# A change to a kernel

A Trainium2 kernel in raw Bass. Each change is traced through the code before it is run; then its result is given, and at the end why.

## The inputs

From the reference program:

~~~python
kernel_name = 'mk_gnn_ffn_d1_gnn_r8_2cc276'
~~~

The reference program's inputs, by name, type and shape:

~~~text
x: float32 [6250, 256]
src: int32 [100000]
dst: int32 [100000]
L0_gnn_W: float32 [256, 256]
L0_gnn_a_left: float32 [8, 32]
L0_gnn_a_right: float32 [8, 32]
L0_ffn_W_gat: float32 [256, 16]
L0_ffn_att_src: float32 [4, 4]
L0_ffn_att_dst: float32 [4, 4]
L0_ffn_b_gat: float32 [16]
L0_ffn_ln_gamma: float32 [16]
L0_ffn_ln_beta: float32 [16]
L0_ffn_W1: float32 [4, 256, 512]
L0_ffn_b1: float32 [4, 512]
L0_ffn_W2: float32 [4, 512, 256]
L0_ffn_b2: float32 [4, 256]
L0_ffn_edge_index: int32 [2, 131072]
~~~

## The kernel

This version passes the check below. Parts that the changes do not touch are left out, as marked.

~~~python
import concourse.bass as bass
from concourse import mybir
from contextlib import ExitStack
P = 128
N_NODES, D = 6250, 256
TILES = -(-N_NODES // P)
LAST_ROWS = N_NODES - (TILES - 1) * P
NODES_PAD = TILES * P
SLOT = 256
CHUNKS = SLOT // P
SPI = 8
HALF = SPI // 2
# ... lines 13 to 16 left out
G_EDGES, F_EDGES = 100000, 131072
G_CHUNK_ROWS = -(-G_EDGES // SLOT)
G_ITERS = -(-(G_CHUNK_ROWS + TILES - 1) // SPI)
G_SLOTS = G_ITERS * SPI
# ... lines 21 to 23 left out
F_SLOTS = F_ITERS * SPI
assert F_SLOTS >= (F_EDGES + TILES * (SLOT - 1)) // SLOT
ALL_SLOTS = G_SLOTS + F_SLOTS
G_BLOCKS, F_BLOCKS = -(-G_SLOTS // P), -(-F_SLOTS // P)
EPP = F_EDGES // P
SC_HALF = -(-EPP // (2 * G_ITERS))
SC_COLS = 2 * SC_HALF * G_ITERS
LIST_LEN = F_BLOCKS * P * SLOT
TRASH = LIST_LEN
LIST_ALL = LIST_LEN + SC_COLS * P
SRC_BITS = 13
SRC_SPAN = 1 << SRC_BITS
# ... lines 36 to 50 left out
GNN = Gat(G_HEADS, G_CH, 0, G_ITERS)
FFN = Gat(F_HEADS, F_CH, G_ITERS, F_ITERS)
def build(nc, x, src, dst, g_w, a_left, a_right, w_gat, att_src, att_dst, b_gat, ln_gamma, ln_beta,
          w1, b1, w2, b2, edge_index, out, dbg=None):
    f32, bf16, i32 = mybir.dt.float32, mybir.dt.bfloat16, mybir.dt.int32
    ALU, ACT, AX = mybir.AluOpType, mybir.ActivationFunctionType, mybir.AxisListType
    ctx = ExitStack()
    with ctx:
# ... lines 59 to 62 left out
        def sem(name):
            return ctx.enter_context(nc.semaphore(name))
# ... lines 65 to 71 left out
        X = sb("X", [P, TILES, D])
# ... lines 73 to 77 left out
        ROW = sb("ROW", [P, P])
# ... lines 79 to 81 left out
        IDF = sb("IDF", [P, P])
        IDB = sb("IDB", [P, P], bf16)
        ONES = sb("ONES", [P, P])
# ... lines 85 to 95 left out
        TB = sb("TB", [P, 2, 2 * G_HEADS])
# ... lines 97 to 128 left out
        CNT = sb("CNT", [P, TILES])
        CNT2 = sb("CNT2", [P, TILES])
        Q = sb("Q", [P, TILES])
        QI = sb("QI", [P, TILES], i32)
        THR = sb("THR", [P, TILES])
        BASE = sb("BASE", [P, TILES])
        SLOT0 = sb("SLOT0", [P, TILES + 1])
        NSL = sb("NSL", [P, TILES])
        ZERO = sb("ZERO", [P, TILES])
        TCOL = sb("TCOL", [P, G_BLOCKS + F_BLOCKS])
# ... lines 139 to 142 left out
        sizes = [2 * ALL_SLOTS, 2 * ALL_SLOTS, SC_COLS, SC_COLS, SPI * CHUNKS * GNN.W, 4 * SLOT, SLOT, 4 * SLOT, SLOT,
                 2 * CHUNKS * GNN.A]
        LOOP = sb("LOOP", [P, sum(sizes)])
        at = [sum(sizes[:k]) for k in range(len(sizes) + 1)]
        part = [LOOP[:, at[k]:at[k + 1]] for k in range(len(sizes))]
        IDX = part[0].bitcast(i32).rearrange("p (g k) -> p g k", k=CHUNKS)
        DL = part[1].rearrange("p (g k) -> p g k", k=CHUNKS)
        POS = part[2].bitcast(i32)
        REC = part[3].bitcast(i32)
        R = part[4].rearrange("p (s k w) -> p s k w", s=SPI, k=CHUNKS)
        SF = part[5].rearrange("p (s k n) -> p s k n", s=4, k=CHUNKS)
        NE = part[6].bitcast(bf16).rearrange("p (s k n) -> p s k n", s=2, k=CHUNKS)
        ST = part[7].rearrange("p (s k n) -> p s k n", s=4, k=CHUNKS)
        ELT = part[8].bitcast(bf16)[0:3 * G_HEADS].rearrange("p (s k n) -> p s k n", s=2, k=CHUNKS)
        MSG = part[9].rearrange("p (s k a) -> p s k a", s=2, k=CHUNKS)
        HP = HALF * G_HEADS
        DT = S16A[:, :, :].rearrange("p t c -> p (t c)")[0:HP, 0:SLOT]
        NF = S16A[:, :, :].rearrange("p t c -> p (t c)")[0:HP, SLOT:2 * SLOT + 1]
        PEN = S16B[:, :, :].rearrange("p t c -> p (t c)")[0:HP, 0:SLOT + 1]
        SCN = S16B[:, :, :].rearrange("p t c -> p (t c)")[0:HP, SLOT + 1:2 * SLOT + 1]
        LAST = ELR[:, :, :].rearrange("p t c -> p (t c)")[0:HP, 0:SLOT]
        UB = HF[:, :, :].rearrange("p t c -> p (t c)")[:, 0:2 * CHUNKS * HALF * 2 * G_HEADS] \
# ... lines 165 to 172 left out
        assert w_at[-1] <= at[-1]
        W1S = LOOP[:, w_at[0]:w_at[1]].rearrange("p (e k n) -> p e k n", e=EXPERTS, k=2)
        W2S = LOOP[:, w_at[1]:w_at[2]].rearrange("p (e f n) -> p e f n", e=EXPERTS, f=FB)
        HH = LOOP[:, w_at[2]:w_at[3]].rearrange("p (f n) -> p f n", f=FB)
        OUTS = LOOP[:, w_at[3]:w_at[4]].rearrange("p (j n) -> p j n", n=D)
        B2R = LOOP[:, w_at[4]:w_at[5]].rearrange("p (e n) -> p e n", e=EXPERTS)
        assert 8 * EPP <= (TILES - 1) * D
# ... lines 180 to 192 stand in the diff
        OP = pb("OP", [P, 512])
        s_x = sem("s_x"); s_w = sem("s_w"); s_pad = sem("s_pad"); s_padt = sem("s_padt")
        s_ge = sem("s_ge"); s_fe = sem("s_fe"); s_rows = sem("s_rows"); s_fill = sem("s_fill"); s_fillt = sem("s_fillt")
        s_fw = sem("s_fw"); s_ew = sem("s_ew"); s_c = sem("s_c"); s_iota = sem("s_iota")
        dv = sem("dv")
        s_wt = sem("s_wt"); s_pe = sem("s_pe"); s_act = sem("s_act")
        s_cidx = sem("s_cidx"); s_lrow = sem("s_lrow"); s_flist = sem("s_flist"); s_lf = sem("s_lf"); s_ltr = sem("s_ltr"); s_lcp = sem("s_lcp")
        s_xn = sem("s_xn"); s_pt = sem("s_pt"); s_xt = sem("s_xt"); s_pj = sem("s_pj"); s_ev = sem("s_ev"); s_stg = sem("s_stg")
        s_stat = sem("s_stat"); s_hist = sem("s_hist"); s_rk = sem("s_rk")
        s_tdma = [sem(f"s_tdma{r}") for r in range(2)]
        s_td2 = sem("s_td2"); s_ready = sem("s_ready")
        s_stage = [sem(f"s_stage{h}") for h in range(2)]
        s_sc = [sem(f"s_sc{h}") for h in range(2)]
        s_row = [sem(f"s_row{s}") for s in range(SPI)]
        s_tick = sem("s_tick")
        s_sf = sem("s_sf"); s_ne = sem("s_ne"); s_tr = sem("s_tr"); s_elt = sem("s_elt"); s_stc = sem("s_stc")
        s_mask = sem("s_mask"); s_red = sem("s_red"); s_b2 = sem("s_b2"); s_b3 = sem("s_b3"); s_b4 = sem("s_b4")
        s_er = sem("s_er"); s_dlt = sem("s_dlt"); s_mset = sem("s_mset"); s_alpha = sem("s_alpha")
        s_gat = sem("s_gat"); s_c1 = sem("s_c1"); s_c2 = sem("s_c2"); s_c3 = sem("s_c3"); s_lg = sem("s_lg")
        s_wexp = sem("s_wexp"); s_msg = sem("s_msg"); s_out = sem("s_out"); s_e1 = sem("s_e1"); s_acc = sem("s_acc")
# ... lines 213 to 219 stand in the diff
        def wait(eng, semaphore, value):
            if not (isinstance(value, int) and value < 1):
                eng.wait_ge(semaphore, value)
        def span(first, last):
            return range(-2 if first else 0, SPI + (2 if last else 0))
        def staged(gat, i):
            return 64 * i + 64 if gat is GNN else 64 * G_ITERS + 32 * (i - G_ITERS) + 32
        def has(slot, first, last):
# ... lines 228 to 233 left out
        def _(sp):
            with nc.allow_non_contiguous_dma("small rows"):
                XL = 8
                for j in range(0, TILES - 1, XL):
                    sp.dma_start(X[:, j:j + XL, :], x_full[:, j:j + XL, :]).then_inc(s_x, 16)
# ... lines 239 to 244 stand in the diff
                        sp.dma_start(ACOL[:, b, c:c + 1],
                                     a.rearrange("h (c one) -> (h c) one", one=1)[b * P:(b + 1) * P, :]).then_inc(s_w, 16)
                for rows, a in ((src_rows, src), (dst_rows, dst)):
                    flat = rows.rearrange("a b -> (a b)")
# ... lines 249 to 265 left out
                def table_rows(i, r):
                    sp.wait_ge(s_stg, 2 * i + r + 1)
                    sp.dma_start(g_table[bass.ds(256 * i + P * r, P), 0:D], STG[:, r, 0:D]).then_inc(s_tdma[r], 16)
                with sp.Fori(0, TILES // 2) as i:
                    for r in range(2):
# ... lines 271 to 278 stand in the diff
                def stage(gat, i, h):
                    if gat is GNN:
                        if not (isinstance(i, int) and i == 0):
                            sp.wait_ge(s_sc[h], 16 * SC_HALF * i)
                        sp.dma_start(POSB[:, h, :], POS[:, bass.ds((2 * i + h) * SC_HALF, SC_HALF)]).then_inc(s_stage[h], 16)
                        sp.dma_start(RECB[:, h, :], REC[:, bass.ds((2 * i + h) * SC_HALF, SC_HALF)]).then_inc(s_stage[h], 16)
                    if not (isinstance(i, int) and i == 0):
# ... lines 286 to 288 left out
                    sp.dma_start(IDXB[:, h, :, :], IDX[:, bass.ds(SPI * i + HALF * h, HALF), :]).then_inc(s_stage[h], 16)
                    sp.dma_start(DLB[:, h, :, :], DL[:, bass.ds(SPI * i + HALF * h, HALF), :]).then_inc(s_stage[h], 16)
                sp.wait_ge(s_lcp, 1)
                for j in range(0, TILES - 1, XL):
                    sp.dma_start(X[:, j:j + XL, :], x_full[:, j:j + XL, :]).then_inc(s_x2, 16)
                for gat in (GNN, FFN):
                    if gat is FFN:
                        sp.wait_ge(s_sc[0], 16 * SC_HALF * G_ITERS)
                        sp.wait_ge(s_sc[1], 16 * SC_HALF * G_ITERS)
                        for b in range(F_BLOCKS):
                            if b:
                                sp.wait_ge(s_lf, G_BLOCKS + b)
# ... lines 301 to 315 left out
                with sp.Fori(0, TILES // 4) as i:
                    sp.wait_ge(s_add[EXPERTS - 1], 4 * i + 4)
                    sp.dma_start(out[bass.ds(i * 4 * P, 4 * P), :].rearrange("(j p) d -> p j d", p=P), OUTS).then_inc(s_st, 16)
                sp.wait_ge(s_add[EXPERTS - 1], TILES)
                sp.dma_start(out[(TILES - 1) * P:N_NODES, :], OUTS[0:LAST_ROWS, 0, :]).then_inc(s_st, 16)
                sp.wait_ge(s_st, 16 * (TILES // 4 + 1))
        @block.gpsimd
        def _(pool):
            pool.iota(ROWI[:, :], pattern=[[1, P]], base=0, channel_multiplier=0).then_inc(s_iota, 1)
            pool.iota(COLI[:, :], pattern=[[0, 1]], base=0, channel_multiplier=1).then_inc(s_iota, 1)
            pool.iota(POS[:, EPP:SC_COLS], pattern=[[1, SC_COLS - EPP]], base=TRASH + F_EDGES,
                      channel_multiplier=SC_COLS - EPP).then_inc(s_iota, 1)
            pool.memset(REC[:, EPP:SC_COLS], 0).then_inc(s_iota, 1)
# ... lines 329 to 332 left out
            pool.memset(FILL, P * SRC_SPAN).then_inc(s_fillt, 1)
            pool.wait_ge(s_pad, 64)
            pool.wait_ge(s_cidx, 1)
            for b in range(G_BLOCKS):
                if b:
                    pool.wait_ge(s_lf, b)
                for k, rows in enumerate((src_rows, dst_rows)):
                    pool.indirect_dma_start(out=LI[:, k, :], out_offset=None, in_=rows,
                                            in_offset=bass.IndirectOffsetOnAxis(ap=CIDX[:, b:b + 1], axis=0)).then_inc(s_lrow, 16)
            def half(gat, i, h):
                table = g_table if gat is GNN else f_table
                for pair in range(2):
# ... lines 345 to 350 left out
                    pool.tensor_tensor(TICK[:, 0:1], TICK[:, 1:2], TICK[:, 2:3], ALU.add).then_inc(s_tick, 1)
                    for s in range(first, first + HALF // 2):
                        for k in range(CHUNKS):
                            pool.indirect_dma_start(out=R[:, h * HALF + s, k, 0:gat.W], out_offset=None, in_=table,
                                                    in_offset=bass.IndirectOffsetOnAxis(ap=IDXB[:, h, s, k:k + 1], axis=0)
                                                    ).then_inc(s_row[h * HALF + s], 16)
                    for c in range(pair * SC_HALF // 2, (pair + 1) * SC_HALF // 2 if gat is GNN else 0):
# ... lines 358 to 364 stand in the diff
                    pool.wait_ge(s_tdma[0], 16 * (TILES // 2 + 1))
                    pool.wait_ge(s_tdma[1], 16 * (TILES // 2))
                pool.wait_ge(s_ready, 16 * (k + 1))
                for h in range(2):
                    half(gat, gat.i0, h)
                with pool.Fori(gat.i0 + 1, gat.i1) as i:
# ... lines 371 to 373 left out
        def _(act):
# ... lines 375 to 381 left out
                        act.activation(IDX[:, g0:g0 + w, k], TR[0][:, k * P:k * P + w], ACT.Copy)
                        act.activation(DL[:, g0:g0 + w, k], TR[1][:, k * P:k * P + w], ACT.Copy)
                    act.activation(TROW[0:1, g0:g0 + w], GP[0:1, 0:w], ACT.Copy).then_inc(s_act, 1)
# ... lines 385 to 401 stand in the diff
                    g = n0 + s
                    if gat is GNN and s % HALF == HALF - 1 and has(s + 1, first, last):
                        n = 2 * it + (s + 1) // HALF
                        act.wait_ge(s_t1, n + 1)
                        wait(act, s_nf, n)
                        act.activation(DT, XP[0:HP, 0, SLOT:2 * SLOT], ACT.Copy).then_inc(s_dt, 1)
                    if has(s - 1, first, last):
                        act.wait_ge(s_lg, g)
                        wait(act, s_out, g - 2)
                        act.activation(MSG[:, (s - 1) % 2, :, 0:gat.A].rearrange("p k (h c) -> p k h c", c=C + 1)[:, :, :, C],
                                       LG[:, (s - 1) % 2, :, 0:H], ACT.Exp).then_inc(s_wexp, 1)
                    if gat is GNN and s % HALF == HALF - 1 and has(s + 1, first, last):
                        n = 2 * it + (s + 1) // HALF
                        act.wait_ge(s_t2, n + 1)
                        wait(act, s_u, 4 * (n - 1))
# ... lines 417 to 419 left out
                    if has(s + 2, first, last):
# ... lines 421 to 431 left out
                        wait(act, s_gat, g - 1)
# ... lines 433 to 438 left out
                    if has(s, first, last):
                        act.wait_ge(s_dlt, g + 1)
                        wait(act, s_acc, g - 3)
                        act.activation(AL[:, s % 4, 0:H], DLT[:, s % 2, 0:H], ACT.Exp).then_inc(s_alpha, 1)
                    if gat is GNN and s % HALF == HALF - 2 and has(s + 2, first, last):
                        n, h = 2 * it + (s + 2) // HALF, (s + 2) // HALF % 2
                        wait(act, s_t1, n)
# ... lines 446 to 450 left out
                        act.activation(DH, DLB[:, h, :, :].rearrange("p s k -> p k s").unsqueeze(3).to_broadcast([P, CHUNKS, HALF, H]),
                                       ACT.Copy).then_inc(s_eh, 1)
            act.wait_ge(s_wt, 1)
            for b in range(2):
                act.activation(WA[:, b, 0:D], bank(b, D), ACT.Copy)
# ... lines 456 to 467 stand in the diff
                steps(GNN, i, False, False)
# ... lines 469 to 480 stand in the diff
            steps(FFN, FFN.i1 - 1, False, True)
            rstd(2)
            act.wait_ge(s_var, 4)
            act.activation(S4[:, 1, :, :], S4[:, 0, :, :], ACT.Exp).then_inc(s_sd, 1)
            act.wait_ge(s_wt, 2)
            act.activation(B1C[:, :], GP[:, 0:EXPERTS * FB], ACT.Copy).then_inc(s_act, 1)
            act.wait_ge(s_act, 2 + G_BLOCKS + F_BLOCKS + 1)
# ... lines 488 to 501 left out
        def _(pe):
            pe.wait_ge(s_w, 80)
            pe.wait_ge(s_rows, 1)
            for kb in range(2):
                for ob in range(2):
                    pe.transpose(XP[:, kb, ob * P:(ob + 1) * P], WSB[:, ob, kb * P:(kb + 1) * P], IDF[:, :])
                for ob in range(2):
# ... lines 509 to 516 stand in the diff
                    pe.wait_ge(s_lf, n + 1)
                    if n:
                        pe.wait_ge(s_act, 2 + n)
                    for k in range(CHUNKS):
# ... lines 521 to 543 stand in the diff
                    g, q = n0 + s, s % 2
                    pe.wait_ge(s_sf, g + 1)
                    if s % HALF == HALF - 1:
                        pe.sem_inc(s_dlb[s // HALF % 2], 32)
                    wait(pe, s_stc, g - 1)
# ... lines 549 to 556 left out
                    for k in range(CHUNKS):
                        if gat is GNN:
                            last = pe.transpose(TR[q][:, k * P:(k + 1) * P], SF[:, s % 4, k, :], IDF[:, :])
                        else:
                            last = pe.transpose(TR[q][:, k * 64:(k + 1) * 64].bitcast(bf16), NE[:, q, k, :], IDB[:, :])
                    last.then_inc(s_tr, 1)
                def masked_logits(s):
# ... lines 564 to 568 left out
                    for k in range(CHUNKS):
# ... lines 570 to 572 left out
                        for h in range(HB):
                            last = pe.matmul(o[:, h, :], SEL2[0:3 * H, h, :], ELT[0:3 * H, q, k, :],
                                             start=False, stop=(h == HB - 1))
                    last.then_inc(s_mask, 1)
                def rows_of_logits(s):
                    n, h = 2 * it + s // HALF, s // HALF % 2
                    pe.wait_ge(s_eh, n + 1)
                    wait(pe, s_scan, n)
                    wait(pe, s_dt, n)
                    for k in range(CHUNKS):
                        pe.transpose(XP[0:HP, 0, k * P:(k + 1) * P], EH[:, k, :, :].rearrange("p s h -> p (s h)"), IDF[:, :])
                    for k in range(CHUNKS):
                        last = pe.transpose(XP[0:HP, 0, SLOT + k * P:SLOT + (k + 1) * P],
                                            DH[:, k, :, :].rearrange("p s h -> p (s h)"), IDF[:, :])
                    last.then_inc(s_t1, 1)
                def maxima_back(s):
# ... lines 589 to 591 left out
                    for k in range(CHUNKS):
                        o = XP[:, 1, k * 64:(k + 1) * 64].rearrange("p (s v) -> p s v", s=HALF)
                        pe.matmul(o[:, :, 0:H], LAST[:, k * P:(k + 1) * P], IDF[0:HP, 0:HP], start=True, stop=True, skip_group_check=True)
                        last = pe.matmul(o[:, :, H:2 * H], PEN[:, 1 + k * P:1 + (k + 1) * P], IDF[0:HP, 0:HP], start=True, stop=True, skip_group_check=True)
                    last.then_inc(s_t2, 1)
                def maxima(s):
# ... lines 598 to 600 left out
                    wait(pe, s_b2, g - 1)
                    for k in range(CHUNKS):
                        last = pe.matmul(XP[:, 2 + s % 2, 0:2 * H], SF[:, s % 4, k, :], UB[:, s // HALF % 2, k, s % HALF, :],
                                         start=(k == 0), stop=(k == CHUNKS - 1))
                    last.then_inc(s_u, 1)
                def at_edges(s):
# ... lines 607 to 610 left out
                    wait(pe, s_c3, g)
                    for k in range(CHUNKS):
                        last = pe.matmul(GP[:, k * 2 * H:(k + 1) * 2 * H], ST[:, s % 4, k, :], TB[:, q, 0:2 * H],
                                         start=True, stop=True, skip_group_check=True)
                    last.then_inc(s_gat, 1)
                def sums(s):
                    g = n0 + s
                    pe.wait_ge(s_msg, g + 1)
                    wait(pe, s_acc, g)
                    for k in range(CHUNKS):
                        last = pe.matmul(OP[:, 0:gat.A], SF[:, s % 4, k, :], MSG[:, s % 2, k, 0:gat.A],
                                         start=(k == 0), stop=(k == CHUNKS - 1))
                    last.then_inc(s_out, 1)
                for s in span(first, last_):
# ... lines 625 to 628 left out
                    if gat is GNN and s % HALF == HALF - 1 and has(s + 1, first, last_):
                        maxima_back(s + 1)
                    if gat is GNN and has(s + 1, first, last_):
                        maxima(s + 1)
                    if has(s + 2, first, last_):
                        selection_t(s + 2)
                    if gat is GNN and s % HALF == HALF - 2 and has(s + 2, first, last_):
# ... lines 636 to 662 stand in the diff
            steps(FFN, FFN.i1 - 1, False, True)
            pe.wait_ge(s_fw, 16 * 7)
            pe.wait_ge(s_acc, ALL_SLOTS)
            pe.transpose(GP[:, 0:EXPERTS * FB], B1R[:, :], IDF[0:16, 0:16]).then_inc(s_wt, 1)
            pe.wait_ge(s_ew, 16 * 9)
            XTA = ACC[:, :, :, :].rearrange("p t h c -> p (t h c)")[:, 0:2 * NODES_PAD].rearrange("p (k n) -> p k n", k=2)
            def expert(i, cols):
                start0 = isinstance(i, int) and i == 0
                for e in range(EXPERTS):
                    for f in range(FB):
# ... lines 673 to 675 left out
                        for k in range(2):
                            last = pe.matmul(XP[:, f, 0:cols], W1S[:, e, k, f * P:(f + 1) * P],
                                             XTA[:, k, bass.ds(i * 4 * P, cols)], start=(k == 0), stop=(k == 1))
                        last.then_inc(s_h1, 1)
# ... lines 680 to 684 left out
                    for j in range(cols // P):
                        for f in range(FB):
                            last = pe.matmul((TR[0], TR[1], GP, OP)[j][:, 0:D], HH[:, f, j * P:(j + 1) * P], W2S[:, e, f, :],
                                             start=(f == 0), stop=(f == FB - 1))
                    last.then_inc(s_y, 1)
            pe.wait_ge(s_act, 2 + G_BLOCKS + F_BLOCKS + 1)
# ... lines 691 to 695 left out
        def _(dve):
            chain = [0]
            def link(ins):
                chain[0] += 1
                ins.then_inc(dv, 1)
                dve.wait_ge(dv, chain[0])
            def layer_stats(k):
# ... lines 703 to 705 left out
                link(dve.tensor_tensor(MEAN[:, :], STAT[:, :, 1], STAT[:, :, 4], ALU.add))
                link(dve.tensor_scalar(MEAN[:, :], MEAN[:, :], 0.5, None, ALU.mult))
                link(dve.tensor_tensor(VAR[:, :], STAT[:, :, 1], STAT[:, :, 4], ALU.subtract))
                link(dve.tensor_tensor(VAR[:, :], VAR[:, :], VAR[:, :], ALU.mult))
                link(dve.tensor_scalar(VAR[:, :], VAR[:, :], 0.25, LN_EPS, ALU.mult, ALU.add))
                link(dve.tensor_tensor(RSTD[:, :], STAT[:, :, 2], STAT[:, :, 5], ALU.add))
                link(dve.tensor_scalar(RSTD[:, :], RSTD[:, :], 1.0 / D, None, ALU.mult))
                link(dve.tensor_tensor(VAR[:, :], VAR[:, :], RSTD[:, :], ALU.add))
# ... lines 714 to 725 stand in the diff
                t = 2 * i + r
                tau = (TILES if phase else 0) + t
                ps = (GP, OP)[r]
                if phase == 0:
                    dve.wait_ge(s_stg, tau + 1)
                    dve.tensor_scalar(ACC[:, bass.ds(t, 1), :, 0:G_CH].squeeze(1),
                                      STG[:, r, 0:D].rearrange("p (h c) -> p h c", h=G_HEADS), 1.0, None, ALU.mult)
                    dve.tensor_scalar(ELR[:, bass.ds(t, 1), :].squeeze(1), STG[:, r, D:D + 2 * G_HEADS], 1.0, None, ALU.mult).then_inc(s_ev, 1)
                else:
# ... lines 735 to 753 stand in the diff
                dve.tensor_copy(et[:, :, 0:H], el)
                link(dve.tensor_copy(spl[:, :, 0:H], el))
                link(dve.tensor_tensor(t1, el, spl[:, :, 0:H], ALU.subtract))
                link(dve.tensor_copy(spl[:, :, H:2 * H], t1))
                link(dve.tensor_tensor(t2, t1, spl[:, :, H:2 * H], ALU.subtract))
                link(dve.tensor_copy(spl[:, :, 2 * H:3 * H], t2))
                dve.tensor_copy(em[:, :, 0:H], er)
                link(dve.tensor_tensor(t1, el, er, ALU.add))
                link(dve.scalar_tensor_tensor(em[:, :, H:2 * H], t1, SLOPE, t1, ALU.mult, ALU.max))
            def slot_tiles(first, blocks, qcols):
                for b in range(blocks):
                    link(dve.tensor_scalar(SCOL[:, :], COL[:, :], float(P * b), None, ALU.add))
                    link(dve.tensor_scalar(JUNK[:, 0:TILES - 1], qcols, SCOL[:, 0:1], None, ALU.is_le, ALU.add,
                                           accum_out=TCOL[:, first + b:first + b + 1]))
# ... lines 768 to 771 left out
            dve.wait_ge(s_iota, 4)
# ... lines 773 to 783 left out
            for sel, H in ((SEL, G_HEADS), (SEL2, F_HEADS)):
                link(dve.tensor_reduce(JUNK[0:3 * H, 0:H], IDF[0:3 * H, 0:3 * H].rearrange("p (j h) -> p h j", h=H), AX.X, ALU.add))
                link(dve.tensor_copy(sel[:, :, :], JUNK[0:3 * H, 0:H].unsqueeze(2).to_broadcast([3 * H, H, P])))
# ... lines 787 to 789 left out
            link(dve.tensor_reduce(JUNK[:, 0:HPB], IDF[:, :].rearrange("p (h c) -> p h c", c=G_CH), AX.X, ALU.add))
            for b in range(2):
                for c in range(2):
                    o = c * G_HEADS + b * HPB
# ... lines 794 to 813 stand in the diff
            slot_tiles(0, G_BLOCKS, Q[:, 1:TILES])
            dve.sem_inc(s_cidx, 1)
            for b in range(G_BLOCKS):
                dve.wait_ge(s_lrow, 32 * (b + 1))
                if b:
                    dve.wait_ge(s_ltr, b)
                link(dve.tensor_scalar(SCOL[:, :], TCOL[:, b:b + 1], float(P), None, ALU.mult))
# ... lines 821 to 843 stand in the diff
            link(dve.tensor_copy(NSL[:, :], QI[:, :]))
            link(dve.memset(ZERO[:, :], 0.0))
# ... lines 846 to 865 stand in the diff
            def tile_of(slot):
                return dve.value_load(TROW[0:1, bass.ds(slot, 1)], min_val=0, max_val=TILES - 1)
            def steps(gat, it, first, last_):
# ... lines 869 to 871 left out
                def er(s):
                    return em[:, bass.ds(tiles[s], 1), 0:H].squeeze(1)
# ... lines 874 to 879 left out
                base = 0 if gat is GNN else G_SLOTS
                def scan(s, stage):
# ... lines 882 to 884 left out
                    if stage == 0:
                        dve.wait_ge(s_dt, n + 1)
                        wait(dve, s_t2, n)
                        dve.tensor_tensor(NF[:, 1:SLOT], DT[:, 1:SLOT], DT[:, 0:SLOT - 1], ALU.not_equal).then_inc(s_nf, 1)
                    elif stage == 1:
                        dve.wait_ge(s_nf, n + 1)
                        dve.tensor_scalar(PEN, NF, -BIG, None, ALU.mult).then_inc(s_pen, 1)
                    elif stage == 2:
                        dve.wait_ge(s_pen, n + 1)
                        dve.tensor_tensor_scan(SCN, PEN[:, 0:SLOT], XP[0:HP, 0, 0:SLOT], -BIG, ALU.add, ALU.max).then_inc(s_scan, 1)
                    else:
                        dve.wait_ge(s_scan, n + 1)
                        dve.tensor_tensor(LAST, SCN, NF[:, 1:SLOT + 1], ALU.mult).then_inc(s_last, 1)
                for s in span(first, last_):
# ... lines 899 to 902 left out
                    if has_b and gat is FFN:
                        dve.wait_ge(s_mask, g + 1 - base)
# ... lines 905 to 1098 left out
~~~

## The check

Each version is built for the chip and then run in the instruction-level simulator with its race detector on. The run must end, and the outputs must be finite and agree with the reference within bounds. A version can fail by a data race, a semaphore race, a deadlock, NaN or inf, wrong values, a read of memory that it has not written, or a refusal by the build. The simulator fills memory that was never written with NaN and refuses most reads of bytes that still belong to an earlier tile.

## Change 1, to the kernel above

~~~diff
--- before.py
+++ after.py
@@ -180,13 +180,18 @@
         xflat = X[:, :, :].rearrange("p t d -> p (t d)")
         def edges_at(k):
             return xflat[:, k * EPP:(k + 1) * EPP]
-        fdst, fsrc, ftmi = (edges_at(k).bitcast(i32) for k in (0, 1, 7))
-        ftile, fmask, fscan, fpos, ftmp = (edges_at(k) for k in (2, 3, 4, 5, 6))
+        fsrc, ftrash = (edges_at(k).bitcast(i32) for k in (0, 1))
+        fmask, fval, fscan = ([edges_at(k), edges_at(k + 1)] for k in (2, 4, 6))
         HR, HW = 125, G_EDGES // 125
         gdst = part[4][:, 0:HW].bitcast(i32)
         gdstf = part[4][:, HW:2 * HW]
         gjunk = part[4][:, 2 * HW:3 * HW]
         FILL = part[4][:, 3 * HW:3 * HW + LIST_LEN // P // 2].bitcast(i32)
+        FT0 = 3 * HW + LIST_LEN // P // 2
+        assert FT0 + EPP <= sizes[4] and EPP <= sizes[7] and EPP <= sizes[2]
+        fdst = part[7][:, 0:EPP].bitcast(i32)
+        ftile = part[4][:, FT0:FT0 + EPP]
+        fjunk = part[2][:, 0:EPP]
         XP = pb("XP", [P, 4, 512])
         TR = [pb(f"TR{r}", [P, 512]) for r in range(2)]
         GP = pb("GP", [P, 512])
@@ -213,7 +218,7 @@
         s_h1 = sem("s_h1"); s_hh = sem("s_hh"); s_y = sem("s_y"); s_o1 = sem("s_o1"); s_o2 = sem("s_o2")
         s_t1 = sem("s_t1"); s_dlb = [sem(f"s_dlb{h}") for h in range(2)]; s_b1 = sem("s_b1"); s_eh = sem("s_eh"); s_dt = sem("s_dt"); s_nf = sem("s_nf"); s_pen = sem("s_pen"); s_scan = sem("s_scan")
         s_last = sem("s_last"); s_t2 = sem("s_t2"); s_ub = sem("s_ub"); s_u = sem("s_u")
-        s_st = sem("s_st"); s_var = sem("s_var"); s_sd = sem("s_sd"); s_x2 = sem("s_x2"); s_fpos = sem("s_fpos")
+        s_st = sem("s_st"); s_var = sem("s_var"); s_sd = sem("s_sd"); s_x2 = sem("s_x2"); s_fmask = sem("s_fmask"); s_fscan = sem("s_fscan"); s_fval = sem("s_fval"); s_fsum = sem("s_fsum"); s_fd = sem("s_fd")
         s_bias = [sem(f"s_bias{e}") for e in range(EXPERTS)]
         s_add = [sem(f"s_add{e}") for e in range(EXPERTS)]
         block = ctx.enter_context(nc.Block())
@@ -239,6 +244,8 @@
                 sp.wait_ge(s_c, 1)
                 sp.dma_start(X[0:LAST_ROWS, TILES - 1, :], x[(TILES - 1) * P:N_NODES, :]).then_inc(s_x, 16)
                 sp.dma_start(gdst[0:HR, :], dst.rearrange("(p n) -> p n", p=HR)).then_inc(s_ge, 16)
+                e2 = edge_index.rearrange("a (p n) -> a p n", p=P)
+                sp.dma_start(fdst, e2[1]).then_inc(s_fd, 16)
                 sp.dma_start(WSB[:, :, :], g_w.rearrange("(b p) d -> p b d", p=P)).then_inc(s_w, 16)
                 for b in range(2):
                     for c, a in enumerate((a_left, a_right)):
@@ -271,8 +278,6 @@
                         table_rows(i, r)
                 table_rows(TILES // 2, 0)
                 sp.wait_ge(s_xn, TILES)
-                e2 = edge_index.rearrange("a (p n) -> a p n", p=P)
-                sp.dma_start(fdst, e2[1]).then_inc(s_fe, 16)
                 sp.dma_start(fsrc, e2[0]).then_inc(s_fe, 16)
                 sp.wait_ge(s_td2, 1)
                 sp.dma_start(g_table.rearrange("(t p) w -> p t w", p=P)[:, :, D:GNN.W], ET[:, :, :]).then_inc(s_ready, 16)
@@ -358,7 +363,7 @@
                         pool.indirect_dma_start(out=f_list, out_offset=bass.IndirectOffsetOnAxis(ap=POSB[:, h, c:c + 1], axis=0),
                                                 in_=RECB[:, h, c:c + 1], in_offset=None).then_inc(s_sc[h], 16)
             pool.wait_ge(s_xn, TILES)
-            pool.iota(ftmi, pattern=[[1, EPP]], base=TRASH, channel_multiplier=EPP).then_inc(s_iota, 1)
+            pool.iota(ftrash, pattern=[[1, EPP]], base=TRASH + 1, channel_multiplier=EPP).then_inc(s_iota, 1)
             pool.wait_ge(s_fill, 32)
             for k, gat in enumerate((GNN, FFN)):
                 if gat is GNN:
@@ -385,17 +390,31 @@
             def rstd(k):
                 act.wait_ge(s_var, k + 1)
                 act.activation(RSTD[:, :], VAR[:, :], ACT.Sqrt).then_inc(s_sd, 1)
-            def project(phase, i, r):
-                tau = (TILES if phase else 0) + 2 * i + r
-                first = isinstance(tau, int) and tau < 2
+            def turned(phase, t, r):
+                tau = (TILES if phase else 0) + t
                 act.wait_ge(s_pt, tau + 1)
+                wait(act, s_pj, tau - 1)
+                if phase == 1:
+                    act.wait_ge(s_ev, tau - 1)
                 act.activation(XT[:, r, :, :], TR[r][:, 0:2 * P].rearrange("p (k n) -> p k n", k=2), ACT.Copy).then_inc(s_xt, 1)
+            def stage_out(phase, i, r):
+                t = 2 * i + r
                 if phase == 0:
-                    act.wait_ge(s_pj, tau + 1)
-                    if not first:
-                        act.wait_ge(s_tdma[r], 16 * i)
-                        act.wait_ge(s_ev, tau - 1)
+                    act.wait_ge(s_pj, t + 1)
+                    wait(act, s_tdma[r], 16 * i)
+                    wait(act, s_ev, t - 1)
                     act.activation(STG[:, r, :], (GP, OP)[r][:, 0:D + 2 * G_HEADS], ACT.Copy).then_inc(s_stg, 1)
+            def projection(phase):
+                def two(i):
+                    turned(phase, 2 * i + 1, 1)
+                    stage_out(phase, i, 0)
+                    turned(phase, 2 * i + 2, 0)
+                    stage_out(phase, i, 1)
+                turned(phase, 0, 0)
+                two(0)
+                with act.Fori(1, TILES // 2) as i:
+                    two(i)
+                stage_out(phase, TILES // 2, 0)
             def steps(gat, it, first, last):
                 H, C, n0 = gat.H, gat.C, it * SPI
                 for s in span(first, last):
@@ -456,12 +475,7 @@
             for b in range(2):
                 act.activation(WA[:, b, D:D + 16], XP[:, b, D:D + 16], ACT.Copy).then_inc(s_act, 1)
             rstd(0)
-            for r in range(2):
-                project(0, 0, r)
-            with act.Fori(1, TILES // 2) as i:
-                for r in range(2):
-                    project(0, i, r)
-            project(0, TILES // 2, 0)
+            projection(0)
             list_copies(0, G_BLOCKS)
             steps(GNN, 0, True, False)
             with act.Fori(1, G_ITERS - 1) as i:
@@ -469,12 +483,7 @@
             steps(GNN, G_ITERS - 1, False, True)
             list_copies(G_BLOCKS, F_BLOCKS)
             rstd(1)
-            for r in range(2):
-                project(1, 0, r)
-            with act.Fori(1, TILES // 2) as i:
-                for r in range(2):
-                    project(1, i, r)
-            project(1, TILES // 2, 0)
+            projection(1)
             steps(FFN, FFN.i0, True, False)
             with act.Fori(FFN.i0 + 1, FFN.i1 - 1) as i:
                 steps(FFN, i, False, False)
@@ -509,8 +518,6 @@
                     last = pe.matmul(XP[:, kb, D:D + 16], WSB[:, ob, kb * P:(kb + 1) * P], ADIAG[:, ob, :],
                                      start=(ob == 0), stop=(ob == 1), skip_group_check=True)
             last.then_inc(s_wt, 1)
-            pe.wait_ge(s_rows, 2)
-            pe.matmul(XP[:, 2, 0:TILES], ONES[0:HR, :], CNT[0:HR, :], start=True, stop=True).then_inc(s_rk, 1)
             def lists(first, blocks):
                 for b in range(blocks):
                     n = first + b
@@ -521,23 +528,33 @@
                         pe.transpose(TR[0][:, k * P:(k + 1) * P], LF[:, 0, k * P:(k + 1) * P], IDF[:, :])
                         pe.transpose(TR[1][:, k * P:(k + 1) * P], LF[:, 1, k * P:(k + 1) * P], IDF[:, :])
                     pe.transpose(GP[0:1, 0:P], TCOL[:, n:n + 1], IDF[:, :]).then_inc(s_ltr, 1)
-            def project(phase, i, r):
-                tau = (TILES if phase else 0) + 2 * i + r
-                first = isinstance(tau, int) and tau < 2
+            def turn(phase, t, r):
+                tau = (TILES if phase else 0) + t
                 pe.wait_ge(s_xn, tau + 1)
-                if not first:
-                    pe.wait_ge(s_xt, tau - 1)
+                wait(pe, s_xt, tau - 1)
                 for k in range(2):
                     last = pe.transpose(TR[r][:, k * P:(k + 1) * P], XN[:, r, k * P:(k + 1) * P], IDF[:, :])
                 last.then_inc(s_pt, 1)
+            def product(phase, t, r):
+                tau = (TILES if phase else 0) + t
                 pe.wait_ge(s_xt, tau + 1)
-                if not first:
-                    pe.wait_ge(s_stg if phase == 0 else s_ev, tau - 1)
+                wait(pe, s_stg if phase == 0 else s_ev, tau - 1)
                 w = WA if phase == 0 else WGAT
                 cols = D + 16 if phase == 0 else 16
                 for k in range(2):
                     last = pe.matmul((GP, OP)[r][:, 0:cols], XT[:, r, k, :], w[:, k, :], start=(k == 0), stop=(k == 1))
                 last.then_inc(s_pj, 1)
+            def projection(phase):
+                def two(i):
+                    turn(phase, 2 * i + 1, 1)
+                    product(phase, 2 * i, 0)
+                    turn(phase, 2 * i + 2, 0)
+                    product(phase, 2 * i + 1, 1)
+                turn(phase, 0, 0)
+                two(0)
+                with pe.Fori(1, TILES // 2) as i:
+                    two(i)
+                product(phase, TILES - 1, 0)
             def steps(gat, it, first, last_):
                 H, C, HB, n0 = gat.H, gat.C, gat.HB, it * SPI
                 def selection_t(s):
@@ -636,27 +653,30 @@
                         rows_of_logits(s + 2)
                     if has(s - 1, first, last_):
                         sums(s - 1)
-            for r in range(2):
-                project(0, 0, r)
-            with pe.Fori(1, TILES // 2) as i:
-                for r in range(2):
-                    project(0, i, r)
-            project(0, TILES // 2, 0)
-            lists(0, G_BLOCKS)
-            pe.wait_ge(s_rows, 3)
+            projection(0)
+            pe.wait_ge(s_rows, 2)
+            pe.matmul(XP[:, 1, 0:TILES], ONES[0:HR, :], CNT[0:HR, :], start=True, stop=True)
             pe.matmul(XP[:, 2, 0:TILES], ONES[:, :], CNT2[:, :], start=True, stop=True)
             pe.matmul(XP[:, 3, 0:TILES], UPPER[:, :], CNT2[:, :], start=True, stop=True).then_inc(s_rk, 1)
+            lists(0, G_BLOCKS)
+            def add_places(t, r, first=False, last_=False):
+                pe.wait_ge(s_fval, t + 1)
+                for k in range(2):
+                    last = pe.matmul(XP[:, k, :], IDF[:, :], fval[r][:, k * 512:(k + 1) * 512], start=first, stop=last_)
+                last.then_inc(s_fsum, 1)
+            pe.wait_ge(s_lf, G_BLOCKS)
+            add_places(0, 0, first=True)
+            with pe.Fori(0, TILES // 2 - 1) as i:
+                add_places(2 * i + 1, 1)
+                add_places(2 * i + 2, 0)
+            add_places(TILES - 2, 1)
+            add_places(TILES - 1, 0, last_=True)
             steps(GNN, 0, True, False)
             with pe.Fori(1, G_ITERS - 1) as i:
                 steps(GNN, i, False, False)
             steps(GNN, G_ITERS - 1, False, True)
             lists(G_BLOCKS, F_BLOCKS)
-            for r in range(2):
-                project(1, 0, r)
-            with pe.Fori(1, TILES // 2) as i:
-                for r in range(2):
-                    project(1, i, r)
-            project(1, TILES // 2, 0)
+            projection(1)
             steps(FFN, FFN.i0, True, False)
             with pe.Fori(FFN.i0 + 1, FFN.i1 - 1) as i:
                 steps(FFN, i, False, False)
@@ -714,12 +734,9 @@
                 dve.sem_inc(s_var, 1)
                 dve.wait_ge(s_sd, k + 1)
                 link(dve.reciprocal(RSTD[:, :], RSTD[:, :]))
-            def project(phase, i, r):
-                t = 2 * i + r
+            def normalize(phase, t, r):
                 tau = (TILES if phase else 0) + t
-                first = isinstance(tau, int) and tau < 2
-                if not first:
-                    dve.wait_ge(s_pt, tau - 1)
+                wait(dve, s_pt, tau - 1)
                 dve.tensor_scalar(XN[:, r, :], X[:, t, :] if isinstance(t, int) else X[:, bass.ds(t, 1), :].squeeze(1),
                                   MEAN[:, bass.ds(t, 1)], RSTD[:, bass.ds(t, 1)], ALU.subtract, ALU.mult).then_inc(s_xn, 1)
             def project_out(phase, i, r):
@@ -735,19 +752,33 @@
                     dve.wait_ge(s_pj, tau + 1)
                     dve.tensor_scalar(XTA[:, :, bass.ds(t * P, P)], XT[:, r, :, :], 1.0, None, ALU.mult)
                     dve.tensor_scalar(HF[:, bass.ds(t, 1), :].squeeze(1), ps[:, 0:16], 1.0, None, ALU.mult).then_inc(s_ev, 1)
+            def count(t):
+                wait(dve, s_hist, 2 * t - 1)
+                dve.tensor_scalar(gjunk[0:HR, :], gdstf[0:HR, :], THR[0:HR, bass.ds(t, 1)], None, ALU.is_lt, ALU.add,
+                                  accum_out=CNT[0:HR, bass.ds(t, 1)]).then_inc(s_hist, 1)
+                wait(dve, s_hist, 2 * t)
+                dve.tensor_scalar(fjunk, ftile, ROW[:, bass.ds(t, 1)], None, ALU.is_equal, ALU.add,
+                                  accum_out=CNT2[:, bass.ds(t, 1)]).then_inc(s_hist, 1)
             def projection(phase):
+                def tile(i, r, ahead=True):
+                    if phase == 0:
+                        count(2 * i + r)
+                    project_out(phase, i, r)
+                    if ahead:
+                        normalize(phase, 2 * i + r + 2, r)
                 for r in range(2):
-                    project(phase, 0, r)
+                    normalize(phase, r, r)
                 for r in range(2):
-                    project_out(phase, 0, r)
-                with dve.Fori(1, TILES // 2) as i:
+                    tile(0, r)
+                with dve.Fori(1, TILES // 2 - 1) as i:
                     for r in range(2):
-                        project(phase, i, r)
-                    for r in range(2):
-                        project_out(phase, i, r)
-                project(phase, TILES // 2, 0)
-                project_out(phase, TILES // 2, 0)
+                        tile(i, r)
+                tile(TILES // 2 - 1, 0)
+                tile(TILES // 2 - 1, 1, ahead=False)
+                tile(TILES // 2, 0, ahead=False)
                 dve.wait_ge(s_ev, TILES * (phase + 1))
+                if phase == 0:
+                    dve.wait_ge(s_hist, 2 * TILES)
             def logits(el, er, et, em, H):
                 spl = et[:, :, H:H + (3 * H + 1) // 2].bitcast(bf16)
                 t1, t2 = S16A[:, :, 0:H], S16B[:, :, 0:H]
@@ -794,20 +825,18 @@
                     link(dve.tensor_scalar(ADIAG[:, b, o:o + HPB], JUNK[:, 0:HPB], ACOL[:, b, c:c + 1], None, ALU.mult))
             dve.sem_inc(s_rows, 1)
             dve.wait_ge(s_ge, 16)
-            link(dve.tensor_copy(gdstf[0:HR, :], gdst[0:HR, :]))
-            with dve.Fori(1, TILES) as t:
-                dve.tensor_scalar(gjunk[0:HR, :], gdstf[0:HR, :], THR[0:HR, bass.ds(t, 1)], None, ALU.is_lt, ALU.add,
-                                  accum_out=CNT[0:HR, bass.ds(t, 1)]).then_inc(s_hist, 1)
-                dve.wait_ge(s_hist, t)
-            dve.wait_ge(s_hist, TILES - 1)
-            dve.sem_inc(s_rows, 1)
+            dve.tensor_copy(gdstf[0:HR, :], gdst[0:HR, :])
+            dve.wait_ge(s_fd, 16)
+            link(dve.tensor_scalar(REC[:, 0:EPP], fdst, 7, None, ALU.arith_shift_right))
+            link(dve.tensor_copy(ftile, REC[:, 0:EPP]))
             dve.wait_ge(s_x, 16 * (-(-(TILES - 1) // 8) + 1))
             layer_stats(0)
             projection(0)
+            dve.sem_inc(s_rows, 1)
             logits(ELR[:, :, 0:8], ELR[:, :, 8:16], ET, EM, G_HEADS)
             dve.sem_inc(s_td2, 1)
             dve.wait_ge(s_rk, 1)
-            link(dve.tensor_copy(QI[:, :], XP[:, 2, 0:TILES]))
+            link(dve.tensor_copy(QI[:, :], XP[:, 1, 0:TILES]))
             link(dve.tensor_scalar(QI[:, :], QI[:, :], 8, None, ALU.arith_shift_right))
             link(dve.tensor_copy(Q[:, :], QI[:, :]))
             link(dve.tensor_tensor(Q[:, :], Q[:, :], ROW[:, 0:TILES], ALU.add))
@@ -821,23 +850,13 @@
                 dve.tensor_copy(LF[:, 0, :], LI[:, 0, :])
                 link(dve.tensor_copy(LF[:, 1, :], LI[:, 1, :]))
                 dve.tensor_scalar(LF[:, 1, :], LF[:, 1, :], SCOL[:, 0:1], None, ALU.subtract).then_inc(s_lf, 1)
-            dve.wait_ge(s_fe, 32)
+            dve.wait_ge(s_fe, 16)
             dve.wait_ge(s_iota, 5)
-            dve.tensor_copy(fpos, ftmi)
-            link(dve.tensor_scalar(REC[:, 0:EPP], fdst, 7, None, ALU.arith_shift_right))
-            link(dve.tensor_copy(ftile, REC[:, 0:EPP]))
             link(dve.tensor_scalar(REC[:, 0:EPP], fdst, P - 1, None, ALU.bitwise_and))
-            link(dve.tensor_copy(ftmp, REC[:, 0:EPP]))
-            link(dve.tensor_copy(fscan, fsrc))
-            link(dve.tensor_scalar(fscan, fscan, float(N_NODES - 1), None, ALU.min))
-            link(dve.scalar_tensor_tensor(REC[:, 0:EPP], ftmp, float(SRC_SPAN), fscan, ALU.mult, ALU.add))
-            with dve.Fori(0, TILES) as t:
-                dve.tensor_scalar(fmask, ftile, ROW[:, bass.ds(t, 1)], None, ALU.is_equal, ALU.add,
-                                  accum_out=CNT2[:, bass.ds(t, 1)]).then_inc(s_hist, 1)
-                dve.wait_ge(s_hist, t + TILES)
-            dve.wait_ge(s_hist, 2 * TILES - 1)
-            dve.sem_inc(s_rows, 1)
-            dve.wait_ge(s_rk, 2)
+            link(dve.tensor_copy(fval[0], REC[:, 0:EPP]))
+            link(dve.tensor_copy(fscan[0], fsrc))
+            link(dve.tensor_scalar(fscan[0], fscan[0], float(N_NODES - 1), None, ALU.min))
+            link(dve.scalar_tensor_tensor(REC[:, 0:EPP], fval[0], float(SRC_SPAN), fscan[0], ALU.mult, ALU.add))
             link(dve.tensor_scalar(NSL[:, :], XP[:, 2, 0:TILES], float(SLOT - 1), None, ALU.add))
             link(dve.tensor_copy(QI[:, :], NSL[:, :]))
             link(dve.tensor_scalar(QI[:, :], QI[:, :], 8, None, ALU.arith_shift_right))
@@ -846,20 +865,30 @@
             link(dve.memset(SLOT0[:, 0:1], 0.0))
             link(dve.tensor_tensor_scan(SLOT0[:, 1:TILES + 1], NSL[:, :], ZERO[:, :], 0.0, ALU.add, ALU.add))
             link(dve.scalar_tensor_tensor(BASE[:, :], SLOT0[:, 0:TILES], float(SLOT), XP[:, 3, 0:TILES], ALU.mult, ALU.add))
-            link(dve.tensor_scalar(BASE[:, :], BASE[:, :], -1.0, None, ALU.add))
-            with dve.Fori(0, TILES) as t:
-                dve.tensor_scalar(fmask, ftile, ROW[:, bass.ds(t, 1)], None, ALU.is_equal).then_inc(s_fpos, 1)
-                dve.wait_ge(s_fpos, 5 * t + 1)
-                dve.tensor_tensor_scan(fscan, fmask, ZERO[:, 0:1].to_broadcast([P, EPP]), BASE[:, bass.ds(t, 1)],
-                                       ALU.add, ALU.add).then_inc(s_fpos, 1)
-                dve.wait_ge(s_fpos, 5 * t + 2)
-                dve.tensor_tensor(fscan, fscan, ftmi, ALU.subtract).then_inc(s_fpos, 1)
-                dve.wait_ge(s_fpos, 5 * t + 3)
-                dve.tensor_tensor(ftmp, fscan, fmask, ALU.mult).then_inc(s_fpos, 1)
-                dve.wait_ge(s_fpos, 5 * t + 4)
-                dve.tensor_tensor(fpos, fpos, ftmp, ALU.add).then_inc(s_fpos, 1)
-            dve.wait_ge(s_fpos, 5 * TILES)
-            link(dve.tensor_copy(POS[:, 0:EPP], fpos))
+            def mask(t, r):
+                dve.tensor_scalar(fmask[r], ftile, ROW[:, bass.ds(t, 1)], None, ALU.is_equal).then_inc(s_fmask, 1)
+            def place(t, r, more=True):
+                dve.wait_ge(s_fmask, t + 1)
+                wait(dve, s_fval, t - 1)
+                dve.tensor_tensor_scan(fscan[r], fmask[r], ZERO[:, 0:1].to_broadcast([P, EPP]), BASE[:, bass.ds(t, 1)],
+                                       ALU.add, ALU.add).then_inc(s_fscan, 1)
+                if more:
+                    mask(t + 1, 1 - r)
+                dve.wait_ge(s_fscan, t + 1)
+                wait(dve, s_fsum, t - 1)
+                dve.scalar_tensor_tensor(fval[r], ftile, ROW[:, bass.ds(t, 1)], fscan[r], ALU.is_equal, ALU.mult).then_inc(s_fval, 1)
+            mask(0, 0)
+            place(0, 0)
+            place(1, 1)
+            with dve.Fori(1, TILES // 2) as i:
+                for r in range(2):
+                    place(2 * i + r, r)
+            place(TILES - 1, 0, more=False)
+            dve.wait_ge(s_fsum, TILES)
+            places = XP[:, 0:2, :].rearrange("p k n -> p (k n)")
+            link(dve.scalar_tensor_tensor(fval[0], places, 0.0, ftrash, ALU.is_equal, ALU.mult))
+            link(dve.tensor_tensor(fval[1], places, fval[0], ALU.add))
+            link(dve.tensor_scalar(POS[:, 0:EPP], fval[1], -1.0, None, ALU.add))
             slot_tiles(G_BLOCKS, F_BLOCKS, SLOT0[:, 1:TILES])
             dve.wait_ge(s_act, 2 + G_BLOCKS)
             dve.sem_inc(s_lcp, 1)
~~~

### Trace

1. The hunks, in order.
- Buffers: `fsrc`, `ftrash` take X slices 0 and 1; `fmask`, `fval`, `fscan` become pairs on slices 2 to 7. `fdst` moves to `part[7]`, `ftile` to `part[4]` from FT0, `fjunk` to `part[2]`.
- Semaphores: `s_fpos` goes; `s_fmask`, `s_fscan`, `s_fval`, `s_fsum`, `s_fd` come.
- SP: the `fdst` load moves early, onto `s_fd`; `fsrc` alone stays on `s_fe`.
- Pool: the iota base becomes TRASH + 1.
- ACT: `project` splits into `turned` and `stage_out`, one tile ahead.
- PE: `project` splits into `turn` and `product`; the count matmuls move behind the projection, into XP banks 1, 2, 3; `add_places` accumulates into banks 0 and 1.
- DVE: `normalize` runs two tiles ahead; `count` runs inside phase 0; `place` is pipelined; the final POS is built from PSUM.

2. Constants. TILES = 49, TILES // 2 = 24, EPP = 1024, HW = 800. LIST_LEN = 5·128·256 = 163840, so FILL has 640 words and FT0 = 2400 + 640 = 3040. `ftile` ends at 4064. `sizes[4]` = 16·GNN.W, and GNN.W exceeds 256 because `g_table` has columns D:GNN.W, so it is above 4096. `sizes[7]` = 1024. For `sizes[2]`: G_ITERS = 55, SC_HALF = 10, SC_COLS = 1100. The assert holds, and `ftile` clears FILL and `gjunk`.

3. Are the new homes overwritten too early? `ftile` lies under R, `fdst` under ST. R is gathered with indices from IDXB, staged by SP after `sp.wait_ge(s_lcp, 1)`; ST is filled in steps that follow the staging of DLB, behind the same wait. `s_lcp` is raised after the linked POS write, behind every read of `ftile` and `fdst`. `fjunk` covers columns 0:1024 of POS, while Pool's iota writes 1024:1100. The last `fjunk` write is covered by `dve.wait_ge(s_hist, 2 * TILES)`. Aliases in lines 165 to 172 are left out.

4. `fdst` is read after `dve.wait_ge(s_fd, 16)`, one DMA, its own semaphore. `s_fe` now gets 16 from `fsrc` alone and DVE waits for 16. `fsrc` and `ftrash` overwrite X only after `s_xn` reaches 49, when all normalizations have read X. `s_iota` 5 is still four early increments plus this iota.

5. `gdstf` is copied without a link. Two linked DVE instructions follow before `count`, and VectorE is strict FIFO by the Trainium skill's PSUM page, so the wait on a later instruction's increment covers it.

6. `count`. t = 0: both waits are skipped, `s_hist` reaches 1, then 2. t = 1: wait 1, the previous `gjunk` writer; then wait 2, the previous `fjunk` writer. t = 48: waits 95 and 96, ends at 98 = 2·TILES. Column 0 of THR is now read, and its writer is in left-out lines; THR is declared with TILES columns, and the printed lines show no missing write. CNT column 0 was already consumed by the old matmul; it is now written by `count(0)`. `s_rows` reaches 2 only after the 98.

7. Phase 0, could the three engines block? PE order: turn 0, turn 1, product 0, turn 2, product 1. ACT: turned 0, turned 1, stage 0, turned 2, stage 1. DVE: normalize 0, 1, then count 0, out 0, normalize 2. Turn 2 needs `s_xn` 3, thus out 0, thus `s_stg` 1, thus product 0, which PE issued earlier; ACT stages 0 before it waits for turn 2. Middle, i = 10: turn 21 needs normalize 21, behind out 19, behind stage 19, from ACT's previous trip. Last, i = 23: turn 47, product 46, turn 48, product 47; then product 48. DVE's loop ends at i = 22 with normalize 47; `tile(23, 0)` does 48. All counts reach 49 without a cycle.

8. Reuse in phase 0. XN: `normalize` t waits `s_pt` t−1, so turn t−2 has read it. TR: turn t waits `s_xt` t−1. XT: `turned` waits `s_pj` t−1. GP/OP: product t waits `s_stg` t−1. STG: `s_tdma[r]` 16·i and `s_ev` t−1. Each names the instruction two tiles back with the same r.

9. Phase 1 breaks parity: tau 48 and 49 both use r = 0, but `normalize` for tau 49 waits only `s_pt` 48. Could turn 48 still be reading XN[0]? DVE left phase 0 through `dve.wait_ge(s_ev, TILES)`, which follows stage 48, product 48 and turn 48. XT[0] at tau 49: ACT had already waited for `s_pj` 49 in `stage_out`. TR and GP after the second lists: `normalize` needs RSTD, and `rstd(1)` follows ACT's `list_copies`. At tau 51, `act.wait_ge(s_ev, 50)` also covers DVE's read of XT at tau 49.

10. Count matmuls. XP bank 1 was last read by ACT for WA, before `rstd(0)`. DVE reads bank 1 for QI after `s_rk` 1. The old `s_rk` 2 wait is gone, and the single increment sits on the last of three matmuls; matmuls complete in program order. Lists follow, in TR and GP, so DVE's reads of banks 2 and 3 meet no PE write there.

11. `add_places`. It first writes banks 0 and 1 after `s_lf` 4 and `s_fval` 1, both behind DVE's QI, NSL and BASE reads. t = 0 has start on each bank; the loop i = 0..22 does t = 1..46, then 47, 48 with stop. Each matmul is 512 fp32 columns, one bank. No other PE write comes between, so the bits stay set and the sum holds. The values stay below 2^18, and at most one term per edge is nonzero.

12. `place`. t = 0: waits `s_fmask` 1, scans, makes mask 1, waits `s_fscan` 1, raises `s_fval` 1. t = 2: scan into `fscan[0]` waits `s_fval` 1, its old reader; `fval[0]` waits `s_fsum` 1, add 0. `mask(t+1)` overwrites the buffer scanned at t−1, and the previous trip waited `s_fscan` t. t = 47 makes mask 48 in buffer 0; t = 48 makes none. `fval[0]` and `fscan[0]` served as linked scratch beforehand.

13. Does POS keep its value? Previously a matched edge got scan − 1 and an unmatched one TRASH + index. Now BASE lacks the −1, so a match gives scan ≥ 1; a zero sum adds TRASH + 1 + index, and −1 follows. Same numbers, below 2^24.

14. `places` is one PSUM operand over two banks; the Trainium skill's advanced-details page allows one instruction to read several banks, and its PSUM page allows VectorE one PSUM tensor input, as here. `fval[0]` and `fval[1]` are overwritten after `s_fsum` 49. Bank 0 is next written by `rows_of_logits` behind `s_eh`, which needs DLB, staged after `s_lcp`, and bank 1 by the later `maxima_back`. The X reload also follows `s_lcp`, hence PE's last read.

15. No fault was found. The riskiest new access is PE's accumulation from the alternating `fval` in X beside DVE's rewriting, closed by `wait(dve, s_fsum, t - 1)` and `dve.wait_ge(s_fsum, TILES)`. The remaining doubt is THR column 0 and the unseen aliases. The forecast is a pass.

Verdict before the run: it passes the check (chance of passing: 84 in 100).

### Result

The version passed the check.

## Why change 1 passed

A near version failed with a data race:

~~~text
RaceCondition: Single-core race (core 0)
WRITE(X) without proper synchronization with prior op READ(X) which is DVE instruction #389, but this WRITE is only synchronized with DVE instructions through #388.
Prior Instruction I-4193 : DVE TensorScalarPtr wait:S[s_fscan]>=1 out=[dt.float32@X_set+4096:[[12544, 128], [1, 1024]]] in=[dt.float32@LOOP_set+9240:[[14232, 128], [1, 1024]], dt.float32@ROW_set:[[128, 128], [1, 1]], dt.float32@X_set+6144:[[12544, 128], [1, 1024]]] op0=AluOpType.is_equal reverse0=False op1=AluOpType.mult reverse1=False apply_transpose=False is_tensor_scalar_addr=False is_scalar_tensor_tensor=True is_tensor_tensor_scan=False negate_second_output=False  update:S[s_fval]++1
[cut]
~~~

From that version to this one (the hunks that bear on the fault; 2 others are left out):

~~~diff
--- before.py
+++ after.py
@@ -182,6 +182,5 @@
             return xflat[:, k * EPP:(k + 1) * EPP]
         fsrc, ftrash = (edges_at(k).bitcast(i32) for k in (0, 1))
-        fmask, fval = ([edges_at(k), edges_at(k + 1)] for k in (2, 4))
-        fscan, ftmp = edges_at(6), edges_at(7)
+        fmask, fval, fscan = ([edges_at(k), edges_at(k + 1)] for k in (2, 4, 6))
         HR, HW = 125, G_EDGES // 125
         gdst = part[4][:, 0:HW].bitcast(i32)
@@ -871,5 +870,6 @@
             def place(t, r, more=True):
                 dve.wait_ge(s_fmask, t + 1)
-                dve.tensor_tensor_scan(fscan, fmask[r], ZERO[:, 0:1].to_broadcast([P, EPP]), BASE[:, bass.ds(t, 1)],
+                wait(dve, s_fval, t - 1)
+                dve.tensor_tensor_scan(fscan[r], fmask[r], ZERO[:, 0:1].to_broadcast([P, EPP]), BASE[:, bass.ds(t, 1)],
                                        ALU.add, ALU.add).then_inc(s_fscan, 1)
                 if more:
@@ -877,5 +877,5 @@
                 dve.wait_ge(s_fscan, t + 1)
                 wait(dve, s_fsum, t - 1)
-                dve.scalar_tensor_tensor(fval[r], ftile, ROW[:, bass.ds(t, 1)], fscan, ALU.is_equal, ALU.mult).then_inc(s_fval, 1)
+                dve.scalar_tensor_tensor(fval[r], ftile, ROW[:, bass.ds(t, 1)], fscan[r], ALU.is_equal, ALU.mult).then_inc(s_fval, 1)
             mask(0, 0)
             place(0, 0)
~~~

The easiest place to break is the running count inside `place`. A scan writes `fscan[r]`, and a `scalar_tensor_tensor` in the same call reads it. The next call's scan first waits for `s_fmask`, but the mask it waits for was issued before that reader, so this wait says nothing about the reader.

The passing code keeps two buffers and adds `wait(dve, s_fval, t - 1)`. The reader two tiles back raises `s_fval` to t − 1, so at t = 2 the scan into `fscan[0]` waits for 1, the reader of t = 0. At t = 1 the scan goes to `fscan[1]`.

The near version had one `fscan` and no such wait. Its message names the earlier READ, DVE instruction #389, which waits on `s_fscan` >= 1, reads X at 6144 and raises `s_fval`: the t = 0 reader. The writer is cut from the message; it is likely the scan of `place(1, 1)`, ordered only through #388, likely the mask before #389.

The rule comes from the message: a write by one VectorE compute instruction needs synchronization with an earlier one's read of the same bytes, even though both are on one engine. The Trainium skill's VectorE page shows the related read-after-write hazard on one engine; it does not measure this write-after-read case. The near version on a chip: not run.

The trace in hindsight. The forecast was right. Step 12 decided it: in "scan into `fscan[0]` waits `s_fval` 1, its old reader" the scan follows the old reader of its buffer, two tiles back; the near version's scan had to follow the reader of the call before it, since it had one `fscan`, and that ordering was lacking.

Step 11 is false in "both behind DVE's QI, NSL and BASE reads": `s_lf` 4 is raised after the QI read but before NSL and BASE are computed; `s_fval` 1 alone is behind all three. The conclusion stands.

Step 15 ranked `fval` against PE as riskiest, while the near failure lay in `fscan`. Steps 3 and 6 rested on left-out lines, the aliases and the writer of THR column 0; the pass settles both for the simulator, as it does the two-bank read in step 14.

To carry over. When a VectorE loop is pipelined so that a mask or other instruction is issued between a scan and its reader, check that a wait or an explicit drain orders the next write of the scanned buffer after the reader, for example a wait on the reader's own increment or on that of a VectorE compute instruction after it; a wait on that earlier instruction's increment does not.
